# A change to a kernel

A Trainium2 kernel in raw Bass. Each change is traced through the code before it is run; then its result is given, and at the end why.

## The inputs

From the reference program:

~~~python
kernel_name = 'mk_flamingo_gated_d1_seqx_r4_356e8e'
~~~

The reference program's inputs, by name, type and shape:

~~~text
x: float32 [8, 256, 512]
ctx_2048: float32 [8, 256, 512]
g_xattn: float32 [1]
g_ffn: float32 [1]
L0_xattn_theta_w: float32 [128, 256]
L0_xattn_theta_b: float32 [128]
L0_xattn_phi_w: float32 [128, 256]
L0_xattn_phi_b: float32 [128]
L0_xattn_g_w: float32 [128, 256]
L0_xattn_g_b: float32 [128]
L0_xattn_ln_gamma: float32 [128, 512]
L0_xattn_ln_beta: float32 [128, 512]
L0_xattn_out_w: float32 [256, 128]
L0_xattn_out_b: float32 [256]
L0_ffn_Wg: float32 [8, 512, 512]
L0_ffn_Wu: float32 [8, 512, 512]
L0_ffn_Wd: float32 [8, 512, 512]
L0_ffn_Wr: float32 [512, 8]
L0_ffn_temperature: float32 [1]
~~~

## The kernel

This version passes the check below. Parts that the changes do not touch are left out, as marked.

~~~python
import math
from contextlib import ExitStack
import concourse.bass as bass
from concourse import mybir
F32 = mybir.dt.float32
F16 = mybir.dt.float16
U32 = mybir.dt.uint32
ALU = mybir.AluOpType
ACT = mybir.ActivationFunctionType
AX = mybir.AxisListType
ABSMAX = bass.bass_isa.ReduceOp.absmax
P = 128
LN_EPS = 1e-5
GOLDEN_CENTER = 1.0 / math.e
GOLDEN_LOWER = 0.5 - math.log(4.0 / 3.0)
ZONE_LOW = math.log(GOLDEN_LOWER / (1.0 - GOLDEN_LOWER))
EXPONENT_BITS = 0x7F800000
XSCALE = 1024.0
TOP = 2.0 ** 14
TINY = 2.0 ** -100
def build(nc, x, ctx_in, g_xattn, g_ffn, theta_w, theta_b, phi_w, phi_b, g_w, g_b, ln_gamma, ln_beta,
          out_w, out_b, Wg, Wu, Wd, Wr, temperature, out):
    NB, C, T = x.shape
    L = theta_w.shape[0]
    E, D, F = Wg.shape
    CT = C // P
    TT = T // P
    KD = D // P
    KF = F // P
    NT = NB * CT
    TB = 512
    TPB = TB // P
    NBLK = NB * C // TB
    STEPS = E * NBLK
    PAIR = 2 * NBLK
# ... lines 36 to 40 left out
    with ExitStack() as stack:
        def sb(name, shape, dt=F32):
            return stack.enter_context(nc.sbuf_tensor(name, shape, dt))
        def sem(name):
            return stack.enter_context(nc.semaphore(name))
        bank = [stack.enter_context(nc.psum_tensor(f"bank{i}", [P, 512], F32)) for i in range(8)]
# ... lines 47 to 53 left out
        gates = sb("gates", [P, 2])
        inv_temp = sb("inv_temp", [P, 1])
        logits = sb("logits", [P, NT, E])
        mix = sb("mix", [P, NT, E])
        wh1 = sb("wh1", [P, 3, KD, F], F16)
        wl1 = sb("wl1", [P, 3, KD, F], F16)
        def borrowed(of, w, tiles):
            return of[:, w:w + tiles // 2].rearrange("p w k n -> p (w k n)").bitcast(F32) \
                .rearrange("p (j t) -> p j t", t=T)
# ... lines 63 to 105 left out
        total = sb("total", [P, 6, NT])
# ... lines 107 to 110 left out
        silu = sb("silu", [P, 2, TB])
        hbuf = sb("hbuf", [P, KF, TB])
        hh = [sb(f"hh{i}", [P, KF, TB], F16) for i in range(2)]
        hl = [sb(f"hl{i}", [P, KF, TB], F16) for i in range(2)]
        ROUTER, WEIGHTS, HIDDEN = 0, 1, 3
        am = sb("am", [P, 5, 3])
        am_all = sb("am_all", [P, 5, 3])
        pow2 = sb("pow2", [P, 5, 3])
        scale = sb("scale", [P, 5, 3])
        unscale = sb("unscale", [P, 5, 3])
        ham = sb("ham", [P, KF])
# ... lines 122 to 131 left out
        ps_gate = [bank[0], bank[2]]
        ps_up = [bank[1], bank[3]]
        ps_down = [bank[4], bank[5], bank[6], bank[7]]
        const_ready = sem("const_ready")
# ... lines 136 to 142 left out
        projT_ready = sem("projT_ready")
# ... lines 144 to 155 left out
        theta_mm = sem("theta_mm")
# ... lines 157 to 183 left out
        acc_added = sem("acc_added")
# ... lines 185 to 194 left out
        logits_ready = sem("logits_ready")
# ... lines 196 to 200 left out
        route_z = sem("route_z")
        route_exp = sem("route_exp")
        route_step = sem("route_step")
        route_dist = sem("route_dist")
        route_w = sem("route_w")
        mix_ready = sem("mix_ready")
        w_loaded = sem("w_loaded")
        w_am = sem("w_am")
        w_am_all = sem("w_am_all")
        w_scaled = sem("w_scaled")
        wh_ready = sem("wh_ready")
        wl_ready = sem("wl_ready")
        gate_mm = sem("gate_mm")
        up_mm = sem("up_mm")
        silu_ready = sem("silu_ready")
        h_done = sem("h_done")
        ham_done = sem("ham_done")
        h_am = sem("h_am")
        h_am_all = sem("h_am_all")
        h_scaled = sem("h_scaled")
        hh_ready = sem("hh_ready")
        hl_ready = sem("hl_ready")
# ... lines 223 to 226 left out
        PROJ_LOADS, BIAS_LOADS, SMALL_LOADS = 4, 3, 8
        def at(i, turn):
            return isinstance(i, int) and i == turn
        def wait_apart(eng, signal, value):
            if not isinstance(value, int):
                value = eng.snap(value)
            eng.wait_ge(const_ready, 1)
            eng.wait_ge(signal, value)
        block = stack.enter_context(nc.Block())
        LOOP_FROM, LOOP_TO, LAST_TURN = 4, NB - 1, NB + 2
        def turns(eng, turn, after=lambda i: None):
            for i in range(-1, LOOP_FROM):
                turn(i, lambda k, i=i: 0 <= i - k < NB)
            with eng.Fori(LOOP_FROM, LOOP_TO) as i:
                turn(i, lambda k: True)
            for i in range(LOOP_TO, LAST_TURN + 1):
                turn(i, lambda k, i=i: 0 <= i - k < NB)
                after(i)
        def steps(eng, first, turn):
            first()
            with eng.Fori(0, E // 2 - 1) as m:
                for u in range(PAIR):
                    turn(m * PAIR + u, m * 2 + u // NBLK, u, True)
            m = E // 2 - 1
            for u in range(PAIR):
                turn(m * PAIR + u, m * 2 + u // NBLK, u, u < PAIR - 1)
        @block.sync
        def _(sp):
            def load_x(b):
                if not isinstance(b, int) or b >= 1:
                    wait_apart(sp, x_loaded, b * 16)
                sp.dma_start(acc[:, bass.ds(b * CT, CT), :], x_v[b]).then_inc(x_loaded, 16)
            def load_in2(b):
                if not isinstance(b, int) or b >= 1:
                    wait_apart(sp, theta_mm, b)
                    wait_apart(sp, res_ready, b * CT)
                sp.dma_start(in2[:, :, :], ctx_v[b]).then_inc(in2_loaded, 16)
            load_x(0)
            load_in2(0)
            sp.dma_start(proj_raw[:, 0:2, :], theta_w.rearrange("l (k p) -> l k p", p=P)).then_inc(proj_loaded, 16)
            sp.dma_start(proj_raw[:, 2:4, :], phi_w.rearrange("l (k p) -> l k p", p=P)).then_inc(proj_loaded, 16)
            sp.dma_start(proj_raw[:, 4:6, :], g_w.rearrange("l (k p) -> l k p", p=P)).then_inc(proj_loaded, 16)
            sp.dma_start(proj_raw[:, 6:8, :], out_w.rearrange("(k p) l -> p k l", p=P)).then_inc(proj_loaded, 16)
            load_x(1)
            sp.wait_ge(theta_mm, 1)
            for i in range(3):
                sp.dma_start(wraw[:, i], w_v[i][0]).then_inc(w_loaded, 16)
            with sp.Fori(1, NB - 1) as b:
                load_in2(b)
                load_x(b + 1)
            load_in2(NB - 1)
            with sp.Fori(1, E) as e:
                sp.wait_ge(wh_ready, e * 3)
                wait_apart(sp, wl_ready, e * 3)
                for i in range(3):
                    sp.dma_start(wraw[:, i], w_v[i][e]).then_inc(w_loaded, 16)
            for blk in range(NBLK):
                for t in range(TPB):
                    sp.wait_ge(combined, (STEPS - NBLK + blk) * TPB + t + 1)
                    n = blk * TPB + t
                    sp.dma_start(out_v[:, n, :], acc[:, n, :]).then_inc(stored, 16)
            sp.wait_ge(stored, 16 * NT)
        @block.gpsimd
        def _(pool):
            nc.gpsimd.memset(ident[:], 0.0).then_inc(ident_zero, 1)
            nc.gpsimd.memset(mean_w[:], 1.0 / P).then_inc(const_ready, 1)
            nc.gpsimd.memset(neg_half[:], -0.5).then_inc(const_ready, 1)
            pool.wait_ge(ident_zero, 1)
            nc.gpsimd.affine_select(out=ident[:], in_=ident[:], compare_op=ALU.not_equal, fill=1.0, base=0,
                                    pattern=[[-1, P]], channel_multiplier=1).then_inc(const_ready, 1)
            for e in range(E):
                nc.gpsimd.memset(rank[:, :, e], float(E - e)).then_inc(const_ready, 1)
            pool.wait_ge(const_ready, 3)
            def turn(i, has):
                if has(2):
                    pool.wait_ge(veh_ready, i - 2 + 1)
                    nc.gpsimd.tensor_tensor(rstdh[:], veh[:], neg_half[:, 0:1], ALU.pow).then_inc(rstdh_ready, 1)
                if has(0):
                    if at(i, 0):
                        pool.wait_ge(gates_ready, 1)
                        pool.wait_ge(small_loaded, 16 * SMALL_LOADS)
                    if has(1):
                        wait_apart(pool, res_added, i * CT)
                    wait_apart(pool, in2_loaded, i * 16 + 16)
                    for j in range(CT):
                        nc.gpsimd.tensor_scalar(res[:, j], in2[:, j], out_bc[:, j:j + 1], gates[:, 0:1],
                                                ALU.add, ALU.mult).then_inc(res_ready, 1)
                    pool.wait_ge(in1_ready, i * CT + CT)
                    for j in range(CT):
                        pool.wait_ge(res_ready, i * CT + j + 1)
                        a = acc[:, bass.ds(i * CT + j, 1), :].rearrange("p a t -> p (a t)")
                        nc.gpsimd.tensor_tensor(a, a, res[:, j], ALU.add).then_inc(res_added, 1)
                if has(-1):
                    pool.wait_ge(ve1_ready, i + 2)
                    nc.gpsimd.tensor_tensor(rstd1[:], ve1[:], neg_half[:], ALU.pow).then_inc(rstd1_ready, 1)
                if has(2):
                    pool.wait_ge(ve2_ready, i - 2 + 1)
                    nc.gpsimd.tensor_tensor(rstd2[:], ve2[:], neg_half[:], ALU.pow).then_inc(rstd2_ready, 1)
                if at(i, 0):
                    pool.wait_ge(wr_am, 1)
                    nc.gpsimd.partition_all_reduce(am_all[:, ROUTER, 0:1], am[:, ROUTER, 0:1], P, ABSMAX) \
                        .then_inc(wr_am_all, 1)
                if at(i, 1):
                    all_reduce_weights(0, 0)
            def all_reduce_weights(e, par):
                wait_apart(pool, w_am, e * 3 + 3)
                nc.gpsimd.partition_all_reduce(am_all[:, WEIGHTS + par, :], am[:, WEIGHTS + par, :], P, ABSMAX) \
                    .then_inc(w_am_all, 1)
            def all_reduce_hidden(s, hp):
                wait_apart(pool, h_am, s + 1)
                nc.gpsimd.partition_all_reduce(am_all[:, HIDDEN + hp, 0:1], am[:, HIDDEN, 0:1], P, ABSMAX) \
                    .then_inc(h_am_all, 1)
            def step_turn(s, e, u, more):
                if more:
                    all_reduce_hidden(s + 1, (u + 1) % 2)
                if u % NBLK == 0 and not at(e, E - 1):
                    all_reduce_weights(e + 1, (u // NBLK + 1) % 2)
            turns(pool, turn)
            steps(pool, lambda: all_reduce_hidden(0, 0), step_turn)
        def proj_w(which, k):
            return projT[:, 2 * which + k, :]
        @block.scalar
        def _(act):
# ... lines 350 to 364 left out
            def turn(i, has):
# ... lines 366 to 408 left out
                    if has(1):
                        act.wait_ge(tx_mm, i)
                    nc.scalar.copy(gx[:].rearrange("p a l -> p (a l)"), ps_gx[:]).then_inc(gx_ready, 1)
                if has(3):
                    for m in range(2):
                        act.wait_ge(xT_mm, (i - 3) * 2 + m + 1)
                        nc.scalar.activation(
# ... lines 416 to 419 left out
                    act.wait_ge(wr_scaled, 1)
                    nc.scalar.activation(wrh, wr_raw[:], ACT.Copy, scale=scale[:, ROUTER, 0:1]) \
                        .then_inc(wrh_ready, 1)
                if at(i, 2):
                    for w in range(3):
                        weights_high(0, 0, w)
            def weights_high(e, par, w):
                act.wait_ge(w_scaled, e + 1)
                nc.scalar.activation(wh[par][:, w], wraw[:, w], ACT.Copy, scale=scale[:, WEIGHTS + par, w:w + 1]) \
                    .then_inc(wh_ready, 1)
            act.wait_ge(bias_loaded, 16 * BIAS_LOADS)
            turns(act, turn)
            act.wait_ge(route_z, 1)
            nc.scalar.activation(plane[:, 1], plane[:, 0], ACT.Exp, scale=-1.0).then_inc(route_exp, 1)
            act.wait_ge(route_dist, 1)
            nc.scalar.activation(plane[:, 4], plane[:, 3], ACT.Exp, scale=-1.0 / 0.1).then_inc(route_exp, 1)
            nc.scalar.activation(plane[:, 5], plane[:, 3], ACT.Exp, scale=-1.0 / 0.3).then_inc(route_exp, 1)
            def silu_of(s, par):
                for f in range(KF):
                    act.wait_ge(gate_mm, s * KF + f + 1)
                    if not isinstance(s, int) or s * KF + f >= 2:
                        act.wait_ge(h_done, s * KF + f - 1)
                    nc.scalar.activation(silu[:, f % 2], ps_gate[f % 2][:], ACT.Silu, scale=unscale[:, WEIGHTS + par, 0:1]) \
                        .then_inc(silu_ready, 1)
            def hidden_high(s, hp):
                act.wait_ge(h_scaled, s + 1)
                nc.scalar.activation(hh[hp][:], hbuf[:], ACT.Copy, scale=scale[:, HIDDEN + hp, 0:1]) \
                    .then_inc(hh_ready, 1)
            def step_turn(s, e, u, more):
                last = at(e, E - 1)
                if more:
                    silu_of(s + 1, (u + 1) // NBLK % 2)
                    hidden_high(s + 1, (u + 1) % 2)
                if u % NBLK == 1 and not last:
                    act.wait_ge(gate_mm, s * KF + KF)
                    for w in range(3):
                        weights_high(e + 1, (u // NBLK + 1) % 2, w)
            steps(act, lambda: (silu_of(0, 0), hidden_high(0, 0)), step_turn)
        @block.vector
        def _(dve):
            def power_scale(slot, n, scaling, turn, extra):
                sl, seen = slice(0, n), turn * 4
                nc.vector.tensor_scalar(am_all[:, slot, sl], am_all[:, slot, sl], TINY, None, ALU.max) \
                    .then_inc(scaling, 1)
                dve.wait_ge(scaling, seen + 1)
                nc.vector.tensor_scalar(pow2[:, slot, sl].bitcast(U32), am_all[:, slot, sl].bitcast(U32),
                                        EXPONENT_BITS, None, ALU.bitwise_and).then_inc(scaling, 1)
                dve.wait_ge(scaling, seen + 2)
                nc.vector.reciprocal(scale[:, slot, sl], pow2[:, slot, sl]).then_inc(scaling, 1)
                nc.vector.tensor_scalar(unscale[:, slot, sl], pow2[:, slot, sl], extra / TOP, None, ALU.mult) \
                    .then_inc(scaling, 1)
                dve.wait_ge(scaling, seen + 4)
                return nc.vector.tensor_scalar(scale[:, slot, sl], scale[:, slot, sl], TOP, None, ALU.mult)
            def router_weights():
                nc.vector.reciprocal(inv_temp[:], gate_raw[:, 2:3]).then_inc(temp_ready, 1)
                nc.vector.tensor_reduce(am[:, 0, 0:1], wr_raw[:].rearrange("p k e -> p (k e)"), AX.X, ALU.max,
                                        apply_absolute_value=True).then_inc(wr_am, 1)
                dve.wait_ge(wr_am_all, 1)
                power_scale(ROUTER, 1, wr_scaling, 0, 1.0 / XSCALE).then_inc(wr_scaled, 1)
                dve.wait_ge(wr_scaled, 1)
                dve.wait_ge(wrh_ready, 1)
                nc.vector.scalar_tensor_tensor(wrl, wr_raw[:], scale[:, ROUTER, 0:1], wrh, ALU.mult,
                                               ALU.subtract).then_inc(wrl_ready, 1)
            def weights_max(e, par):
                dve.wait_ge(w_loaded, e * 48 + 48)
                for w in range(3):
                    nc.vector.tensor_reduce(am[:, WEIGHTS + par, w:w + 1], wraw[:, w].rearrange("p k n -> p (k n)"),
                                            AX.X, ALU.max, apply_absolute_value=True).then_inc(w_am, 1)
            def weights_scale(e, par):
                dve.wait_ge(w_am_all, e + 1)
                power_scale(WEIGHTS + par, 3, w_scaling, e, 1.0 / XSCALE).then_inc(w_scaled, 1)
            def weights_low(e, par, which=(0, 1, 2)):
                dve.wait_ge(w_scaled, e + 1)
                for w in which:
                    dve.wait_ge(wh_ready, e * 3 + w + 1)
                    nc.vector.scalar_tensor_tensor(
                        wl[par][:, w].rearrange("p k n -> p (k n)"), wraw[:, w].rearrange("p k n -> p (k n)"),
                        scale[:, WEIGHTS + par, w:w + 1], wh[par][:, w].rearrange("p k n -> p (k n)"),
                        ALU.mult, ALU.subtract).then_inc(wl_ready, 1)
            def turn(i, has):
                if has(2):
                    dve.wait_ge(var_mm, i - 1)
                    nc.vector.tensor_scalar(veh[:], ps_var, LN_EPS, None, ALU.add).then_inc(veh_ready, 1)
# ... lines 503 to 514 left out
                    dve.wait_ge(z1_done, i - 1)
                    nc.vector.scalar_tensor_tensor(z[:], z[:], rstdh[:], beta[:], ALU.mult, ALU.add) \
                        .then_inc(z2_done, 1)
                if has(0):
                    for j in range(TT):
                        dve.wait_ge(score_mm, i * TT + j + 1)
                        nc.vector.tensor_reduce(nmax[:, j:j + 1], ps_score[j][:], AX.X, ALU.max,
                                                negate=True).then_inc(rowmax_ready, 1)
                if has(-1):
                    wait_apart(dve, x_loaded, i * 16 + 32)
                    for j in range(CT):
                        a = acc[:, bass.ds((i + 1) * CT + j, 1), :].rearrange("p a t -> p (a t)")
# ... lines 527 to 549 left out
                        a = acc[:, bass.ds((i + 1) * CT + j, 1), :].rearrange("p a t -> p (a t)")
                        nc.vector.tensor_scalar(in1[:, j], a, mv1[:, j, 0:1], rstd1[:, j:j + 1], ALU.subtract,
                                                ALU.mult).then_inc(in1_ready, 1)
                if has(1):
                    dve.wait_ge(mu_mm, i)
                    nc.vector.tensor_copy(muh[:], ps_mu).then_inc(mu_read, 1)
                    dve.wait_ge(mu_read, i * 2 - 1)
# ... lines 557 to 594 left out
                    dve.wait_ge(small_loaded, 16 * SMALL_LOADS)
                    router_weights()
                if at(i, 1):
                    weights_max(0, 0)
                if at(i, 2):
                    weights_scale(0, 0)
                if at(i, 3):
                    weights_low(0, 0, (0, 1))
                if at(i, NB):
                    weights_low(0, 0, (2,))
            turns(dve, turn)
            count = [0]
            def link(ins):
                count[0] += 1
                ins.then_inc(route_step, 1)
                dve.wait_ge(route_step, count[0])
            def per_token(n):
                return total[:, n, :].unsqueeze(2).broadcast_to([P, NT, E])
            Z, EXPZ, INH, DIST, W, FB, T1, T2, M1, M2 = range(10)
            pl = [plane[:, n] for n in range(10)]
            dve.wait_ge(logits_ready, NB)
            dve.wait_ge(const_ready, 3 + E)
            nc.vector.tensor_scalar(pl[Z], logits[:], unscale[:, ROUTER, 0:1], inv_temp[:], ALU.mult, ALU.mult) \
                .then_inc(route_z, 1)
            dve.wait_ge(route_exp, 1)
            link(nc.vector.tensor_scalar(pl[EXPZ], pl[EXPZ], 1.0, None, ALU.add))
            link(nc.vector.reciprocal(pl[INH], pl[EXPZ]))
            link(nc.vector.tensor_scalar(pl[T2], pl[INH], GOLDEN_CENTER, None, ALU.subtract))
            nc.vector.scalar_tensor_tensor(pl[DIST], pl[T2], -1.0, pl[T2], ALU.mult, ALU.max) \
                .then_inc(route_dist, 1)
            dve.wait_ge(route_z, 1)
            link(nc.vector.tensor_scalar(pl[T1], pl[Z], ZONE_LOW, None, ALU.is_ge))
            link(nc.vector.scalar_tensor_tensor(pl[T1], pl[Z], 0.0, pl[T1], ALU.is_le, ALU.mult))
            dve.wait_ge(route_exp, 3)
            link(nc.vector.tensor_tensor(pl[W], pl[W], pl[T1], ALU.mult))
            link(nc.vector.reduce_sum(total[:, 0, :], pl[W], AX.X))
            link(nc.vector.tensor_scalar(total[:, 0, :], total[:, 0, :], 1e-8, None, ALU.is_lt))
            link(nc.vector.tensor_copy(pl[T1], pl[FB]))
            for m in (M1, M2):
                link(nc.vector.tensor_reduce(total[:, 1, :], pl[T1], AX.X, ALU.max))
                link(nc.vector.tensor_tensor(pl[T2], pl[T1], per_token(1), ALU.is_ge))
                link(nc.vector.tensor_tensor(pl[T2], pl[T2], rank[:], ALU.mult))
                link(nc.vector.tensor_reduce(total[:, 2, :], pl[T2], AX.X, ALU.max))
                link(nc.vector.tensor_tensor(pl[m], pl[T2], per_token(2), ALU.is_equal))
                link(nc.vector.scalar_tensor_tensor(pl[T1], pl[m], -2.0, pl[T1], ALU.mult, ALU.add))
            link(nc.vector.tensor_tensor(pl[M1], pl[M1], pl[M2], ALU.add))
            link(nc.vector.tensor_tensor(pl[FB], pl[FB], pl[M1], ALU.mult))
            link(nc.vector.reduce_sum(total[:, 1, :], pl[FB], AX.X))
            link(nc.vector.tensor_scalar(total[:, 1, :], total[:, 1, :], 1e-8, None, ALU.max))
            link(nc.vector.reciprocal(total[:, 2, :], total[:, 1, :]))
            link(nc.vector.tensor_tensor(pl[FB], pl[FB], per_token(2), ALU.mult))
            link(nc.vector.tensor_tensor(pl[FB], pl[FB], per_token(0), ALU.mult))
            link(nc.vector.tensor_scalar(total[:, 3, :], total[:, 0, :], -1.0, 1.0, ALU.mult, ALU.add))
            link(nc.vector.tensor_tensor(pl[W], pl[W], per_token(3), ALU.mult))
            link(nc.vector.tensor_tensor(pl[W], pl[W], pl[FB], ALU.add))
            link(nc.vector.reduce_sum(total[:, 1, :], pl[W], AX.X))
            link(nc.vector.tensor_scalar(total[:, 1, :], total[:, 1, :], 1e-8, None, ALU.max))
            link(nc.vector.reciprocal(total[:, 2, :], total[:, 1, :]))
            link(nc.vector.tensor_scalar(total[:, 2, :], total[:, 2, :], gates[:, 1:2], None, ALU.mult))
            nc.vector.tensor_tensor(mix[:], pl[W], per_token(2), ALU.mult).then_inc(mix_ready, 1)
            dve.wait_ge(mix_ready, 1)
            def hidden(s, par):
                for f in range(KF):
                    if f == 0 and (not isinstance(s, int) or s >= 1):
                        dve.wait_ge(hh_ready, s)
                        dve.wait_ge(hl_ready, s)
                    dve.wait_ge(up_mm, s * KF + f + 1)
                    dve.wait_ge(silu_ready, s * KF + f + 1)
                    nc.vector.scalar_tensor_tensor(hbuf[:, f], ps_up[f % 2][:], unscale[:, WEIGHTS + par, 1:2],
                                                   silu[:, f % 2], ALU.mult, ALU.mult).then_inc(h_done, 1)
                    dve.wait_ge(h_done, s * KF + f + 1)
                    nc.vector.tensor_reduce(ham[:, f:f + 1], hbuf[:, f], AX.X, ALU.max,
                                            apply_absolute_value=True).then_inc(ham_done, 1)
                dve.wait_ge(ham_done, s * KF + KF)
                nc.vector.tensor_reduce(am[:, HIDDEN, 0:1], ham[:], AX.X, ALU.max).then_inc(h_am, 1)
            def hidden_split(s, hp):
                dve.wait_ge(h_am_all, s + 1)
                power_scale(HIDDEN + hp, 1, h_scaling, s, XSCALE).then_inc(h_scaled, 1)
                dve.wait_ge(h_scaled, s + 1)
                dve.wait_ge(hh_ready, s + 1)
                nc.vector.scalar_tensor_tensor(
                    hl[hp][:].rearrange("p k n -> p (k n)"), hbuf[:].rearrange("p k n -> p (k n)"),
                    scale[:, HIDDEN + hp, 0:1], hh[hp][:].rearrange("p k n -> p (k n)"), ALU.mult, ALU.subtract) \
                    .then_inc(hl_ready, 1)
# ... lines 679 to 688 left out
                    nc.vector.scalar_tensor_tensor(a, ps_down[t][:], coef[:, hp, t:t + 1], a, ALU.mult, ALU.add) \
                        .then_inc(combined, 1)
            def first():
                hidden(0, 0)
                hidden_split(0, 0)
            def step_turn(s, e, u, more):
                last = at(e, E - 1)
                local, other = u % NBLK, (u // NBLK + 1) % 2
                if more:
                    hidden(s + 1, (u + 1) // NBLK % 2)
                if local == 1 and not last:
                    weights_scale(e + 1, other)
                if more:
                    hidden_split(s + 1, (u + 1) % 2)
                combine(s, e, u)
                if local == 0 and not last:
                    weights_max(e + 1, other)
                if local == 1 and not last:
                    weights_low(e + 1, other)
            steps(dve, first, step_turn)
        @block.tensor
        def _(pe):
            pe.wait_ge(const_ready, 3)
            pe.wait_ge(proj_loaded, 16 * PROJ_LOADS)
            for n in range(2):
                for a in range(4):
                    last = nc.tensor.transpose(ps_tr[n][:, a * P:(a + 1) * P], proj_raw[:, 4 * n + a, :], ident[:])
                last.then_inc(projT_mm, 1)
            pe.wait_ge(projT_ready, 2)
            def turn(i, has):
                if has(0):
                    pe.wait_ge(in2_loaded, i * 16 + 16)
# ... lines 721 to 759 left out
                        pe.wait_ge(probT_odd if j % 2 else probT_even, (i - 1) * 2 + j // 2 + 1)
                        last = nc.tensor.matmul(ps_tx[:], gx[:, j, :], probT[:, j], start=(j == 0), stop=(j == TT - 1))
                    last.then_inc(tx_mm, 1)
                if has(0):
                    pe.wait_ge(exp_done, i * TT + 1)
                    for j in range(TT):
                        for k in range(CT):
# ... lines 767 to 785 left out
                if has(2):
                    pe.wait_ge(hid_ready, i - 1)
                    for j in range(CT):
# ... lines 789 to 791 left out
                            pe.wait_ge(gx_ready, i + 1)
                        if has(3):
                            pe.wait_ge(acc_added, (i - 3) * CT + j + 1)
                        nc.tensor.matmul(ps_out[j][:], out_wT(j), hid[:], start=True, stop=True).then_inc(out_mm, 1)
                if has(3):
                    pe.wait_ge(xl_ready, (i - 2) * 2)
                    if has(1):
# ... lines 799 to 813 left out
            def out_wT(j):
                return projT[:, 6 + j, :]
            def gate_up(s, e, blk, par, tiles=range(KF)):
                tok = slice(blk * TB, (blk + 1) * TB)
                if blk == 0:
                    pe.wait_ge(wh_ready, e * 3 + 3)
                    pe.wait_ge(wl_ready, e * 3 + 3)
                for f in tiles:
                    cols = slice(f * P, (f + 1) * P)
                    for w, ps, done, used in ((0, ps_gate, gate_mm, silu_ready), (1, ps_up, up_mm, h_done)):
                        if not isinstance(s, int) or s * KF + f >= 2:
                            pe.wait_ge(used, s * KF + f - 1)
                        for k in range(KD):
                            a, b = wh[par][:, w, k, cols], wl[par][:, w, k, cols]
                            nc.tensor.matmul(ps[f % 2][:], a, xh[:, k, tok], start=(k == 0), stop=False)
                            nc.tensor.matmul(ps[f % 2][:], a, xl[:, k, tok], start=False, stop=False)
                            last = nc.tensor.matmul(ps[f % 2][:], b, xh[:, k, tok], start=False, stop=(k == KD - 1))
                        last.then_inc(done, 1)
            def down(s, hp, par):
                if at(s, STEPS - 1):
                    pe.wait_ge(combined, s * TPB)
                pe.wait_ge(hh_ready, s + 1)
                pe.wait_ge(hl_ready, s + 1)
                for t in range(TPB):
                    rows = slice(t * P, (t + 1) * P)
                    for k in range(KF):
                        a, b = hh[hp][:, k, rows], hl[hp][:, k, rows]
                        nc.tensor.matmul(ps_down[t][:], a, wh[par][:, 2, k, :], start=(k == 0), stop=False)
                        nc.tensor.matmul(ps_down[t][:], a, wl[par][:, 2, k, :], start=False, stop=False)
                        last = nc.tensor.matmul(ps_down[t][:], b, wh[par][:, 2, k, :], start=False,
                                                stop=(k == KF - 1))
                    last.then_inc(down_mm, 1)
            def step_turn(s, e, u, more):
                if more:
                    n = u + 1
                    gate_up(s + 1, e + (1 if n % NBLK == 0 else 0), n % NBLK, n // NBLK % 2)
                down(s, u % 2, u // NBLK % 2)
            def after(i):
                if at(i, NB):
                    pe.wait_ge(exp_done, NB * TT)
                    gate_up(0, 0, 0, 0, range(0, 1))
                if at(i, NB + 1):
                    pe.wait_ge(acc_added, NB * CT)
                    gate_up(0, 0, 0, 0, range(1, 2))
            turns(pe, turn, after)
            steps(pe, lambda: gate_up(0, 0, 0, 0, range(2, KF)), step_turn)
_INS = ['x', 'ctx_2048', 'g_xattn', 'g_ffn', 'L0_xattn_theta_w', 'L0_xattn_theta_b', 'L0_xattn_phi_w',
        'L0_xattn_phi_b', 'L0_xattn_g_w', 'L0_xattn_g_b', 'L0_xattn_ln_gamma', 'L0_xattn_ln_beta',
        'L0_xattn_out_w', 'L0_xattn_out_b', 'L0_ffn_Wg', 'L0_ffn_Wu', 'L0_ffn_Wd', 'L0_ffn_Wr',
        'L0_ffn_temperature']
def kernel(**inputs):
# ... lines 865 to 869 left out
    for name in _INS:
        a = _np.ascontiguousarray(inputs[name])
        arrays[f"in_{name}_dram"] = a
        args.append(nc.dram_tensor(f"in_{name}_dram", a.shape, mybir.dt.from_np(a.dtype), kind="ExternalInput").ap())
    args.append(nc.dram_tensor("out_0_dram", inputs['x'].shape, F32, kind="ExternalOutput").ap())
# ... lines 875 to 878 left out
~~~

## The check

Each version is built for the chip and then run in the instruction-level simulator with its race detector on. The run must end, and the outputs must be finite and agree with the reference within bounds. A version can fail by a data race, a semaphore race, a deadlock, NaN or inf, wrong values, a read of memory that it has not written, or a refusal by the build. The simulator fills memory that was never written with NaN and refuses most reads of bytes that still belong to an earlier tile.

## Change 1, to the kernel above

~~~diff
--- before.py
+++ after.py
@@ -202,7 +202,6 @@
         route_exp = sem("route_exp")
         route_step = sem("route_step")
         route_dist = sem("route_dist")
-        route_w = sem("route_w")
         mix_ready = sem("mix_ready")
         w_loaded = sem("w_loaded")
         w_am = sem("w_am")
@@ -242,13 +241,13 @@
             for i in range(LOOP_TO, LAST_TURN + 1):
                 turn(i, lambda k, i=i: 0 <= i - k < NB)
                 after(i)
-        def steps(eng, first, turn):
+        def steps(eng, first, turn, done=0):
             first()
             with eng.Fori(0, E // 2 - 1) as m:
-                for u in range(PAIR):
-                    turn(m * PAIR + u, m * 2 + u // NBLK, u, True)
+                for u in range(done, done + PAIR):
+                    turn(m * PAIR + u, m * 2 + u // NBLK, u % PAIR, True)
             m = E // 2 - 1
-            for u in range(PAIR):
+            for u in range(done, PAIR):
                 turn(m * PAIR + u, m * 2 + u // NBLK, u, u < PAIR - 1)
         @block.sync
         def _(sp):
@@ -268,10 +267,11 @@
             sp.dma_start(proj_raw[:, 4:6, :], g_w.rearrange("l (k p) -> l k p", p=P)).then_inc(proj_loaded, 16)
             sp.dma_start(proj_raw[:, 6:8, :], out_w.rearrange("(k p) l -> p k l", p=P)).then_inc(proj_loaded, 16)
             load_x(1)
-            sp.wait_ge(theta_mm, 1)
+            load_in2(1)
+            load_x(2)
             for i in range(3):
                 sp.dma_start(wraw[:, i], w_v[i][0]).then_inc(w_loaded, 16)
-            with sp.Fori(1, NB - 1) as b:
+            with sp.Fori(2, NB - 1) as b:
                 load_in2(b)
                 load_x(b + 1)
             load_in2(NB - 1)
@@ -326,7 +326,7 @@
                     pool.wait_ge(wr_am, 1)
                     nc.gpsimd.partition_all_reduce(am_all[:, ROUTER, 0:1], am[:, ROUTER, 0:1], P, ABSMAX) \
                         .then_inc(wr_am_all, 1)
-                if at(i, 1):
+                if at(i, 2):
                     all_reduce_weights(0, 0)
             def all_reduce_weights(e, par):
                 wait_apart(pool, w_am, e * 3 + 3)
@@ -409,6 +409,8 @@
                     if has(1):
                         act.wait_ge(tx_mm, i)
                     nc.scalar.copy(gx[:].rearrange("p a l -> p (a l)"), ps_gx[:]).then_inc(gx_ready, 1)
+                if at(i, 3):
+                    weights_high(0, 0, 0)
                 if has(3):
                     for m in range(2):
                         act.wait_ge(xT_mm, (i - 3) * 2 + m + 1)
@@ -420,27 +422,33 @@
                     act.wait_ge(wr_scaled, 1)
                     nc.scalar.activation(wrh, wr_raw[:], ACT.Copy, scale=scale[:, ROUTER, 0:1]) \
                         .then_inc(wrh_ready, 1)
-                if at(i, 2):
-                    for w in range(3):
-                        weights_high(0, 0, w)
+                if at(i, 3):
+                    weights_high(0, 0, 1)
+                if at(i, LOOP_TO):
+                    weights_high(0, 0, 2)
             def weights_high(e, par, w):
                 act.wait_ge(w_scaled, e + 1)
                 nc.scalar.activation(wh[par][:, w], wraw[:, w], ACT.Copy, scale=scale[:, WEIGHTS + par, w:w + 1]) \
                     .then_inc(wh_ready, 1)
+            def silu_of(s, par, f):
+                act.wait_ge(gate_mm, s * KF + f + 1)
+                if not isinstance(s, int) or s * KF + f >= 2:
+                    act.wait_ge(h_done, s * KF + f - 1)
+                nc.scalar.activation(silu[:, f % 2], ps_gate[f % 2][:], ACT.Silu, scale=unscale[:, WEIGHTS + par, 0:1]) \
+                    .then_inc(silu_ready, 1)
+            def after(i):
+                if at(i, NB):
+                    silu_of(0, 0, 0)
+                    silu_of(0, 0, 1)
+                if at(i, NB + 1):
+                    silu_of(0, 0, 2)
             act.wait_ge(bias_loaded, 16 * BIAS_LOADS)
-            turns(act, turn)
+            turns(act, turn, after)
             act.wait_ge(route_z, 1)
             nc.scalar.activation(plane[:, 1], plane[:, 0], ACT.Exp, scale=-1.0).then_inc(route_exp, 1)
             act.wait_ge(route_dist, 1)
             nc.scalar.activation(plane[:, 4], plane[:, 3], ACT.Exp, scale=-1.0 / 0.1).then_inc(route_exp, 1)
             nc.scalar.activation(plane[:, 5], plane[:, 3], ACT.Exp, scale=-1.0 / 0.3).then_inc(route_exp, 1)
-            def silu_of(s, par):
-                for f in range(KF):
-                    act.wait_ge(gate_mm, s * KF + f + 1)
-                    if not isinstance(s, int) or s * KF + f >= 2:
-                        act.wait_ge(h_done, s * KF + f - 1)
-                    nc.scalar.activation(silu[:, f % 2], ps_gate[f % 2][:], ACT.Silu, scale=unscale[:, WEIGHTS + par, 0:1]) \
-                        .then_inc(silu_ready, 1)
             def hidden_high(s, hp):
                 act.wait_ge(h_scaled, s + 1)
                 nc.scalar.activation(hh[hp][:], hbuf[:], ACT.Copy, scale=scale[:, HIDDEN + hp, 0:1]) \
@@ -448,13 +456,14 @@
             def step_turn(s, e, u, more):
                 last = at(e, E - 1)
                 if more:
-                    silu_of(s + 1, (u + 1) // NBLK % 2)
+                    for f in range(KF):
+                        silu_of(s + 1, (u + 1) // NBLK % 2, f)
                     hidden_high(s + 1, (u + 1) % 2)
                 if u % NBLK == 1 and not last:
                     act.wait_ge(gate_mm, s * KF + KF)
                     for w in range(3):
                         weights_high(e + 1, (u // NBLK + 1) % 2, w)
-            steps(act, lambda: (silu_of(0, 0), hidden_high(0, 0)), step_turn)
+            steps(act, lambda: (silu_of(0, 0, 3), hidden_high(0, 0)), step_turn)
         @block.vector
         def _(dve):
             def power_scale(slot, n, scaling, turn, extra):
@@ -480,9 +489,9 @@
                 dve.wait_ge(wrh_ready, 1)
                 nc.vector.scalar_tensor_tensor(wrl, wr_raw[:], scale[:, ROUTER, 0:1], wrh, ALU.mult,
                                                ALU.subtract).then_inc(wrl_ready, 1)
-            def weights_max(e, par):
+            def weights_max(e, par, which=(0, 1, 2)):
                 dve.wait_ge(w_loaded, e * 48 + 48)
-                for w in range(3):
+                for w in which:
                     nc.vector.tensor_reduce(am[:, WEIGHTS + par, w:w + 1], wraw[:, w].rearrange("p k n -> p (k n)"),
                                             AX.X, ALU.max, apply_absolute_value=True).then_inc(w_am, 1)
             def weights_scale(e, par):
@@ -496,6 +505,26 @@
                         wl[par][:, w].rearrange("p k n -> p (k n)"), wraw[:, w].rearrange("p k n -> p (k n)"),
                         scale[:, WEIGHTS + par, w:w + 1], wh[par][:, w].rearrange("p k n -> p (k n)"),
                         ALU.mult, ALU.subtract).then_inc(wl_ready, 1)
+            def hidden(s, par, f):
+                if f == 0 and (not isinstance(s, int) or s >= 1):
+                    dve.wait_ge(hh_ready, s)
+                    dve.wait_ge(hl_ready, s)
+                dve.wait_ge(up_mm, s * KF + f + 1)
+                dve.wait_ge(silu_ready, s * KF + f + 1)
+                nc.vector.scalar_tensor_tensor(hbuf[:, f], ps_up[f % 2][:], unscale[:, WEIGHTS + par, 1:2],
+                                               silu[:, f % 2], ALU.mult, ALU.mult).then_inc(h_done, 1)
+                dve.wait_ge(h_done, s * KF + f + 1)
+                nc.vector.tensor_reduce(ham[:, f:f + 1], hbuf[:, f], AX.X, ALU.max,
+                                        apply_absolute_value=True).then_inc(ham_done, 1)
+                if f == KF - 1:
+                    dve.wait_ge(ham_done, s * KF + KF)
+                    nc.vector.tensor_reduce(am[:, HIDDEN, 0:1], ham[:], AX.X, ALU.max).then_inc(h_am, 1)
+            def after(i):
+                if at(i, NB):
+                    weights_low(0, 0, (2,))
+                    hidden(0, 0, 0)
+                if at(i, NB + 1):
+                    hidden(0, 0, 2)
             def turn(i, has):
                 if has(2):
                     dve.wait_ge(var_mm, i - 1)
@@ -515,11 +544,15 @@
                     dve.wait_ge(z1_done, i - 1)
                     nc.vector.scalar_tensor_tensor(z[:], z[:], rstdh[:], beta[:], ALU.mult, ALU.add) \
                         .then_inc(z2_done, 1)
+                if at(i, NB + 1):
+                    hidden(0, 0, 1)
                 if has(0):
                     for j in range(TT):
                         dve.wait_ge(score_mm, i * TT + j + 1)
                         nc.vector.tensor_reduce(nmax[:, j:j + 1], ps_score[j][:], AX.X, ALU.max,
                                                 negate=True).then_inc(rowmax_ready, 1)
+                if at(i, 3):
+                    weights_scale(0, 0)
                 if has(-1):
                     wait_apart(dve, x_loaded, i * 16 + 32)
                     for j in range(CT):
@@ -550,6 +583,8 @@
                         a = acc[:, bass.ds((i + 1) * CT + j, 1), :].rearrange("p a t -> p (a t)")
                         nc.vector.tensor_scalar(in1[:, j], a, mv1[:, j, 0:1], rstd1[:, j:j + 1], ALU.subtract,
                                                 ALU.mult).then_inc(in1_ready, 1)
+                if at(i, LOOP_TO):
+                    weights_low(0, 0, (1,))
                 if has(1):
                     dve.wait_ge(mu_mm, i)
                     nc.vector.tensor_copy(muh[:], ps_mu).then_inc(mu_read, 1)
@@ -595,14 +630,12 @@
                     dve.wait_ge(small_loaded, 16 * SMALL_LOADS)
                     router_weights()
                 if at(i, 1):
-                    weights_max(0, 0)
+                    weights_max(0, 0, (0, 1))
                 if at(i, 2):
-                    weights_scale(0, 0)
+                    weights_max(0, 0, (2,))
                 if at(i, 3):
-                    weights_low(0, 0, (0, 1))
-                if at(i, NB):
-                    weights_low(0, 0, (2,))
-            turns(dve, turn)
+                    weights_low(0, 0, (0,))
+            turns(dve, turn, after)
             count = [0]
             def link(ins):
                 count[0] += 1
@@ -612,61 +645,51 @@
                 return total[:, n, :].unsqueeze(2).broadcast_to([P, NT, E])
             Z, EXPZ, INH, DIST, W, FB, T1, T2, M1, M2 = range(10)
             pl = [plane[:, n] for n in range(10)]
-            dve.wait_ge(logits_ready, NB)
-            dve.wait_ge(const_ready, 3 + E)
-            nc.vector.tensor_scalar(pl[Z], logits[:], unscale[:, ROUTER, 0:1], inv_temp[:], ALU.mult, ALU.mult) \
-                .then_inc(route_z, 1)
-            dve.wait_ge(route_exp, 1)
-            link(nc.vector.tensor_scalar(pl[EXPZ], pl[EXPZ], 1.0, None, ALU.add))
-            link(nc.vector.reciprocal(pl[INH], pl[EXPZ]))
-            link(nc.vector.tensor_scalar(pl[T2], pl[INH], GOLDEN_CENTER, None, ALU.subtract))
-            nc.vector.scalar_tensor_tensor(pl[DIST], pl[T2], -1.0, pl[T2], ALU.mult, ALU.max) \
-                .then_inc(route_dist, 1)
-            dve.wait_ge(route_z, 1)
-            link(nc.vector.tensor_scalar(pl[T1], pl[Z], ZONE_LOW, None, ALU.is_ge))
-            link(nc.vector.scalar_tensor_tensor(pl[T1], pl[Z], 0.0, pl[T1], ALU.is_le, ALU.mult))
-            dve.wait_ge(route_exp, 3)
-            link(nc.vector.tensor_tensor(pl[W], pl[W], pl[T1], ALU.mult))
-            link(nc.vector.reduce_sum(total[:, 0, :], pl[W], AX.X))
-            link(nc.vector.tensor_scalar(total[:, 0, :], total[:, 0, :], 1e-8, None, ALU.is_lt))
-            link(nc.vector.tensor_copy(pl[T1], pl[FB]))
-            for m in (M1, M2):
+            def route_distances():
+                dve.wait_ge(logits_ready, NB)
+                dve.wait_ge(const_ready, 3 + E)
+                nc.vector.tensor_scalar(pl[Z], logits[:], unscale[:, ROUTER, 0:1], inv_temp[:], ALU.mult, ALU.mult) \
+                    .then_inc(route_z, 1)
+                dve.wait_ge(route_exp, 1)
+                link(nc.vector.tensor_scalar(pl[EXPZ], pl[EXPZ], 1.0, None, ALU.add))
+                link(nc.vector.reciprocal(pl[INH], pl[EXPZ]))
+                link(nc.vector.tensor_scalar(pl[T2], pl[INH], GOLDEN_CENTER, None, ALU.subtract))
+                nc.vector.scalar_tensor_tensor(pl[DIST], pl[T2], -1.0, pl[T2], ALU.mult, ALU.max) \
+                    .then_inc(route_dist, 1)
+            def route_zone():
+                dve.wait_ge(route_z, 1)
+                link(nc.vector.tensor_scalar(pl[T1], pl[Z], ZONE_LOW, None, ALU.is_ge))
+                link(nc.vector.scalar_tensor_tensor(pl[T1], pl[Z], 0.0, pl[T1], ALU.is_le, ALU.mult))
+                dve.wait_ge(route_exp, 3)
+                link(nc.vector.tensor_tensor(pl[W], pl[W], pl[T1], ALU.mult))
+                link(nc.vector.reduce_sum(total[:, 0, :], pl[W], AX.X))
+                link(nc.vector.tensor_scalar(total[:, 0, :], total[:, 0, :], 1e-8, None, ALU.is_lt))
+                link(nc.vector.tensor_copy(pl[T1], pl[FB]))
+            def route_top(m):
                 link(nc.vector.tensor_reduce(total[:, 1, :], pl[T1], AX.X, ALU.max))
                 link(nc.vector.tensor_tensor(pl[T2], pl[T1], per_token(1), ALU.is_ge))
                 link(nc.vector.tensor_tensor(pl[T2], pl[T2], rank[:], ALU.mult))
                 link(nc.vector.tensor_reduce(total[:, 2, :], pl[T2], AX.X, ALU.max))
                 link(nc.vector.tensor_tensor(pl[m], pl[T2], per_token(2), ALU.is_equal))
                 link(nc.vector.scalar_tensor_tensor(pl[T1], pl[m], -2.0, pl[T1], ALU.mult, ALU.add))
-            link(nc.vector.tensor_tensor(pl[M1], pl[M1], pl[M2], ALU.add))
-            link(nc.vector.tensor_tensor(pl[FB], pl[FB], pl[M1], ALU.mult))
-            link(nc.vector.reduce_sum(total[:, 1, :], pl[FB], AX.X))
-            link(nc.vector.tensor_scalar(total[:, 1, :], total[:, 1, :], 1e-8, None, ALU.max))
-            link(nc.vector.reciprocal(total[:, 2, :], total[:, 1, :]))
-            link(nc.vector.tensor_tensor(pl[FB], pl[FB], per_token(2), ALU.mult))
-            link(nc.vector.tensor_tensor(pl[FB], pl[FB], per_token(0), ALU.mult))
-            link(nc.vector.tensor_scalar(total[:, 3, :], total[:, 0, :], -1.0, 1.0, ALU.mult, ALU.add))
-            link(nc.vector.tensor_tensor(pl[W], pl[W], per_token(3), ALU.mult))
-            link(nc.vector.tensor_tensor(pl[W], pl[W], pl[FB], ALU.add))
-            link(nc.vector.reduce_sum(total[:, 1, :], pl[W], AX.X))
-            link(nc.vector.tensor_scalar(total[:, 1, :], total[:, 1, :], 1e-8, None, ALU.max))
-            link(nc.vector.reciprocal(total[:, 2, :], total[:, 1, :]))
-            link(nc.vector.tensor_scalar(total[:, 2, :], total[:, 2, :], gates[:, 1:2], None, ALU.mult))
-            nc.vector.tensor_tensor(mix[:], pl[W], per_token(2), ALU.mult).then_inc(mix_ready, 1)
-            dve.wait_ge(mix_ready, 1)
-            def hidden(s, par):
-                for f in range(KF):
-                    if f == 0 and (not isinstance(s, int) or s >= 1):
-                        dve.wait_ge(hh_ready, s)
-                        dve.wait_ge(hl_ready, s)
-                    dve.wait_ge(up_mm, s * KF + f + 1)
-                    dve.wait_ge(silu_ready, s * KF + f + 1)
-                    nc.vector.scalar_tensor_tensor(hbuf[:, f], ps_up[f % 2][:], unscale[:, WEIGHTS + par, 1:2],
-                                                   silu[:, f % 2], ALU.mult, ALU.mult).then_inc(h_done, 1)
-                    dve.wait_ge(h_done, s * KF + f + 1)
-                    nc.vector.tensor_reduce(ham[:, f:f + 1], hbuf[:, f], AX.X, ALU.max,
-                                            apply_absolute_value=True).then_inc(ham_done, 1)
-                dve.wait_ge(ham_done, s * KF + KF)
-                nc.vector.tensor_reduce(am[:, HIDDEN, 0:1], ham[:], AX.X, ALU.max).then_inc(h_am, 1)
+            def route_fallback():
+                link(nc.vector.tensor_tensor(pl[M1], pl[M1], pl[M2], ALU.add))
+                link(nc.vector.tensor_tensor(pl[FB], pl[FB], pl[M1], ALU.mult))
+                link(nc.vector.reduce_sum(total[:, 1, :], pl[FB], AX.X))
+                link(nc.vector.tensor_scalar(total[:, 1, :], total[:, 1, :], 1e-8, None, ALU.max))
+                link(nc.vector.reciprocal(total[:, 2, :], total[:, 1, :]))
+                link(nc.vector.tensor_tensor(pl[FB], pl[FB], per_token(2), ALU.mult))
+                link(nc.vector.tensor_tensor(pl[FB], pl[FB], per_token(0), ALU.mult))
+            def route_mix():
+                link(nc.vector.tensor_scalar(total[:, 3, :], total[:, 0, :], -1.0, 1.0, ALU.mult, ALU.add))
+                link(nc.vector.tensor_tensor(pl[W], pl[W], per_token(3), ALU.mult))
+                link(nc.vector.tensor_tensor(pl[W], pl[W], pl[FB], ALU.add))
+                link(nc.vector.reduce_sum(total[:, 1, :], pl[W], AX.X))
+                link(nc.vector.tensor_scalar(total[:, 1, :], total[:, 1, :], 1e-8, None, ALU.max))
+                link(nc.vector.reciprocal(total[:, 2, :], total[:, 1, :]))
+                link(nc.vector.tensor_scalar(total[:, 2, :], total[:, 2, :], gates[:, 1:2], None, ALU.mult))
+                nc.vector.tensor_tensor(mix[:], pl[W], per_token(2), ALU.mult).then_inc(mix_ready, 1)
+                dve.wait_ge(mix_ready, 1)
             def hidden_split(s, hp):
                 dve.wait_ge(h_am_all, s + 1)
                 power_scale(HIDDEN + hp, 1, h_scaling, s, XSCALE).then_inc(h_scaled, 1)
@@ -689,13 +712,27 @@
                     nc.vector.scalar_tensor_tensor(a, ps_down[t][:], coef[:, hp, t:t + 1], a, ALU.mult, ALU.add) \
                         .then_inc(combined, 1)
             def first():
-                hidden(0, 0)
+                route_distances()
+                hidden(0, 0, 3)
+                route_zone()
                 hidden_split(0, 0)
+                hidden(1, 0, 0)
+                route_top(M1)
+                hidden(1, 0, 1)
+                route_top(M2)
+                hidden(1, 0, 2)
+                route_fallback()
+                hidden(1, 0, 3)
+                hidden_split(1, 1)
+                route_mix()
+                combine(0, 0, 0)
+                weights_max(1, 1)
             def step_turn(s, e, u, more):
                 last = at(e, E - 1)
                 local, other = u % NBLK, (u // NBLK + 1) % 2
                 if more:
-                    hidden(s + 1, (u + 1) // NBLK % 2)
+                    for f in range(KF):
+                        hidden(s + 1, (u + 1) // NBLK % 2, f)
                 if local == 1 and not last:
                     weights_scale(e + 1, other)
                 if more:
@@ -705,7 +742,7 @@
                     weights_max(e + 1, other)
                 if local == 1 and not last:
                     weights_low(e + 1, other)
-            steps(dve, first, step_turn)
+            steps(dve, first, step_turn, 1)
         @block.tensor
         def _(pe):
             pe.wait_ge(const_ready, 3)
@@ -714,7 +751,7 @@
                 for a in range(4):
                     last = nc.tensor.transpose(ps_tr[n][:, a * P:(a + 1) * P], proj_raw[:, 4 * n + a, :], ident[:])
                 last.then_inc(projT_mm, 1)
-            pe.wait_ge(projT_ready, 2)
+            pe.wait_ge(projT_ready, 1)
             def turn(i, has):
                 if has(0):
                     pe.wait_ge(in2_loaded, i * 16 + 16)
@@ -760,6 +797,8 @@
                         pe.wait_ge(probT_odd if j % 2 else probT_even, (i - 1) * 2 + j // 2 + 1)
                         last = nc.tensor.matmul(ps_tx[:], gx[:, j, :], probT[:, j], start=(j == 0), stop=(j == TT - 1))
                     last.then_inc(tx_mm, 1)
+                if at(i, 0):
+                    pe.wait_ge(projT_ready, 2)
                 if has(0):
                     pe.wait_ge(exp_done, i * TT + 1)
                     for j in range(TT):
@@ -792,6 +831,8 @@
                             pe.wait_ge(gx_ready, i + 1)
                         if has(3):
                             pe.wait_ge(acc_added, (i - 3) * CT + j + 1)
+                        if at(i, NB + 1):
+                            pe.wait_ge(h_done, 2)
                         nc.tensor.matmul(ps_out[j][:], out_wT(j), hid[:], start=True, stop=True).then_inc(out_mm, 1)
                 if has(3):
                     pe.wait_ge(xl_ready, (i - 2) * 2)
@@ -816,8 +857,8 @@
             def gate_up(s, e, blk, par, tiles=range(KF)):
                 tok = slice(blk * TB, (blk + 1) * TB)
                 if blk == 0:
-                    pe.wait_ge(wh_ready, e * 3 + 3)
-                    pe.wait_ge(wl_ready, e * 3 + 3)
+                    pe.wait_ge(wh_ready, e * 3 + 2)
+                    pe.wait_ge(wl_ready, e * 3 + 2)
                 for f in tiles:
                     cols = slice(f * P, (f + 1) * P)
                     for w, ps, done, used in ((0, ps_gate, gate_mm, silu_ready), (1, ps_up, up_mm, h_done)):
@@ -829,9 +870,13 @@
                             nc.tensor.matmul(ps[f % 2][:], a, xl[:, k, tok], start=False, stop=False)
                             last = nc.tensor.matmul(ps[f % 2][:], b, xh[:, k, tok], start=False, stop=(k == KD - 1))
                         last.then_inc(done, 1)
-            def down(s, hp, par):
+            def down(s, e, u):
+                hp, par = u % 2, u // NBLK % 2
                 if at(s, STEPS - 1):
                     pe.wait_ge(combined, s * TPB)
+                if u % NBLK == 0:
+                    pe.wait_ge(wh_ready, e * 3 + 3)
+                    pe.wait_ge(wl_ready, e * 3 + 3)
                 pe.wait_ge(hh_ready, s + 1)
                 pe.wait_ge(hl_ready, s + 1)
                 for t in range(TPB):
@@ -847,16 +892,19 @@
                 if more:
                     n = u + 1
                     gate_up(s + 1, e + (1 if n % NBLK == 0 else 0), n % NBLK, n // NBLK % 2)
-                down(s, u % 2, u // NBLK % 2)
+                down(s, e, u)
             def after(i):
-                if at(i, NB):
+                if at(i, NB - 1):
                     pe.wait_ge(exp_done, NB * TT)
                     gate_up(0, 0, 0, 0, range(0, 1))
+                if at(i, NB):
+                    pe.wait_ge(acc_added, (NB - 1) * CT)
+                    gate_up(0, 0, 0, 0, range(1, 2))
                 if at(i, NB + 1):
-                    pe.wait_ge(acc_added, NB * CT)
-                    gate_up(0, 0, 0, 0, range(1, 2))
+                    gate_up(0, 0, 0, 0, range(2, 3))
             turns(pe, turn, after)
-            steps(pe, lambda: gate_up(0, 0, 0, 0, range(2, KF)), step_turn)
+            pe.wait_ge(acc_added, NB * CT)
+            steps(pe, lambda: gate_up(0, 0, 0, 0, range(3, KF)), step_turn)
 _INS = ['x', 'ctx_2048', 'g_xattn', 'g_ffn', 'L0_xattn_theta_w', 'L0_xattn_theta_b', 'L0_xattn_phi_w',
         'L0_xattn_phi_b', 'L0_xattn_g_w', 'L0_xattn_g_b', 'L0_xattn_ln_gamma', 'L0_xattn_ln_beta',
         'L0_xattn_out_w', 'L0_xattn_out_b', 'L0_ffn_Wg', 'L0_ffn_Wu', 'L0_ffn_Wd', 'L0_ffn_Wr',
~~~

### Trace

1. Hunks in order.
- `route_w` semaphore deleted.
- `steps` gains `done`: the trip range shifts, and `u % PAIR` is passed.
- SP: `load_in2(1)` and `load_x(2)` come before the `wraw` loads, the bare `theta_mm` wait goes, and the Fori starts at 2.
- Pool: `all_reduce_weights(0, 0)` moves from turn 1 to turn 2.
- ACT: `weights_high(0,0,·)` is split over turns 3, 3 and NB-1; `silu_of` is per f; a new `after` issues f=0,1 after turn NB and f=2 after NB+1.
- DVE: `weights_max`, `weights_scale` and `weights_low` are spread over turns; `hidden` is per f, with f=0 after NB, f=1 inside turn NB+1 and f=2 after NB+1; routing is cut into functions, interleaved with `hidden(0,0,3)` and all of `hidden(1,…)`; `steps(dve, first, step_turn, 1)`.
- PE: `projT_ready` is split 1 then 2; `h_done` 2 is awaited before `ps_out` in turn NB+1; `gate_up` waits for two weights and `down` for the third; early gate tiles move one turn earlier; `acc_added` NB*CT moves after the turns.

2. `route_w`: does a printed line use it? None does. A user in a left-out line would be a name error, but no printed line shows one.

3. `steps` with done=1. Trip m=0 gives u=1..PAIR, so s=1..PAIR; at u=PAIR, e = 0+2 and `u % PAIR` = 0, which is step PAIR of expert 2. Trip m=1 starts at s=PAIR+1. The last m = E/2-1 runs u=1..PAIR-1, and its u=0 was the previous trip's last. Step 0 must be in `first`: it holds hidden(1), `hidden_split(1, 1)`, `combine(0, 0, 0)` and `weights_max(1, 1)`, the same work as step_turn(0). Every step occurs once.

4. SP: could the weights load too early or hang? `load_in2(1)` waits `theta_mm` 1, so the removed wait is still implied. It also waits `res_ready` CT, produced in Pool's turn 0, which needs no weights. x(2) waits `x_loaded` 32. DVE first needs `w_loaded` 48 at the end of turn 1. The Fori then does b=2 on, so no load is lost or doubled.

5. Weight preparation. DVE increments `w_am` by 2 at the end of turn 1 and by 1 at the end of turn 2. Pool waits for 3 at the end of its turn 2, when its other turn-2 work is issued, so DVE turn 2 is not blocked by it. DVE `weights_scale` in turn 3 waits `w_am_all` 1. ACT's `weights_high(0,0,0)` sits after the gx copy and waits `w_scaled` 1; before that point DVE needs scores of turn 3, which precede the gx copy. `weights_low` (0) waits `wh_ready` 1, (1) waits 2 in turn NB-1, and (2) waits 3 after NB, raised by ACT at the end of turn NB-1. Each count is reached by an earlier producer.

6. `gate_up` with `e * 3 + 2`: ACT and DVE produce w=0,1,2 in order, and gate/up read only w=0,1. `down` reads w=2 and waits `e * 3 + 3` at `u % NBLK == 0`. SP reloads `wraw` only at `wh_ready` and `wl_ready` 3. Closed. `xh` for block 0: PE waits `xl_ready` (i-2)*2 in turn NB-1, which is NB-3 batches, and 512 tokens lie in the first batches.

7. Banks 0 and 1: f=0 is written after turn NB-1, gated by `exp_done` NB*TT. It stays until `hidden(0,0,0)` after DVE turn NB. Could PE turn NB overwrite it? Turns NB+1 and NB+2 already coexisted with f=0 in the passing kernel. Only the has(1) work of turn NB is new company, `ps_tx` and `ps_mu` among it. The bank map is left out, so `ps_tx` and `ps_mu` cannot be placed. A gx still unread is covered if the partly printed `pe.wait_ge(gx_ready, i + 1)` runs in turn NB-1, where value NB fits. No fault is printed; this stays the main uncertainty.

8. Banks 2 and 3: f=1 is written after PE turn NB, behind `acc_added` (NB-1)*CT, so `ps_out` of all earlier batches has been read. The last batch's `ps_out` is written in turn NB+1. Would it hit live f=1? `pe.wait_ge(h_done, 2)` stands before the matmul; `h_done` 2 comes from `hidden(0,0,1)`, which itself waited `silu_ready` 2, so both banks are consumed. f=3 later rewrites them after `acc_added` NB*CT and `h_done` 2. The transposes of turn NB+1 are the has(3) kind that turn NB+2 formerly ran with f=1 resident.

9. Does that wait close a cycle? PE in turn NB+1 needs DVE's `hidden(0,0,1)`. DVE reaches it after `z2_done` work, then needs `up_mm` 2 (PE after NB) and `silu_ready` 2 (ACT after NB, needing only `gate_mm` 2). ACT's f=1 has no `h_done` wait since 1 < 2. DVE's after(NB) `hidden(0,0,0)` needs `up_mm` 1 and `silu_ready` 1. The variance for the last batch is needed at the top of DVE turn NB+1; its PE producer is left out, but the `hid_ready` wait already puts it before `ps_out`. No printed cycle.

10. f=2: PE after NB+1 waits `silu_ready` 1 and `h_done` 1; ACT waits `gate_mm` 3 and `h_done` 1; DVE waits count 3 of each. f=3: PE waits 2 and 2, ACT waits `h_done` 2. Silu slots 0 and 1 are released by those same waits. `hidden(0,0,3)` implies KF=4: `ham_done` 4, one `h_am`.

11. Routing interleave. ACT after its turns waits `route_z`, exp, `route_dist`, two exps, then silu f=3. DVE issues `route_distances`, which raises `route_dist`, before `hidden(0,0,3)`, so ACT gets past. `route_zone` waits `route_exp` 3. Planes and `total` are not touched by hidden, and each dependent pair still has `link`. `mix` is awaited before combine(0).

12. Hidden(1) before `combine(0)`: hidden(1,0,0) waits `hh_ready` 1 and `hl_ready` 1, so `hbuf` is free. `am` HIDDEN is rewritten only after `h_am_all` 1, awaited in `hidden_split(0, 0)`. PE `down(0)` needs `hl_ready` 1, after `logits_ready` was awaited. `down(1)` follows `gate_up(2)`, whose f=3 waits `h_done` 10, issued after `combine(0)`; so `ps_down` is safe. Combine's coefficients are left out.

13. `projT_ready` 1: theta and phi read projT 0..3, the first group; g and out read 4..7 after the new wait for 2 in turn 0. DVE has no printed copy of projT outside turns, so the copies are presumably in ACT's left-out prologue, in order; `ps_tr[1]` sharing a bank with theta cannot be checked.

14. Weighing: every printed count is reached, and every reuse has a wait. The riskiest access is `ps_out` of the last batch over f=1, closed by `pe.wait_ge(h_done, 2)`. Residual risk lies in the unseen bank map for turn NB and `ps_tr[1]`. The forecast is a pass.

Verdict before the run: it passes the check (chance of passing: 73 in 100).

### Result

The version passed the check.

## Why change 1 passed

A near version failed with a semaphore race:

~~~text
SemaphoreRace: DVE (I-1213) waits for semaphore $171 w_loaded >= 16, which can be met by SP (I-69) (incremented it to 16) and also by SP (I-71) (incremented it to 48): on hardware the wait may pass after either.
~~~

From that version to this one:

~~~diff
--- before.py
+++ after.py
@@ -491,6 +491,6 @@
                                                ALU.subtract).then_inc(wrl_ready, 1)
             def weights_max(e, par, which=(0, 1, 2)):
+                dve.wait_ge(w_loaded, e * 48 + 48)
                 for w in which:
-                    dve.wait_ge(w_loaded, (e * 3 + w + 1) * 16)
                     nc.vector.tensor_reduce(am[:, WEIGHTS + par, w:w + 1], wraw[:, w].rearrange("p k n -> p (k n)"),
                                             AX.X, ALU.max, apply_absolute_value=True).then_inc(w_am, 1)
~~~

The change splits `weights_max(0, 0)` into `(0, 1)` in turn 1 and `(2,)` in turn 2. SP issues three loads into `wraw` back to back, each adding 16 to the one semaphore `w_loaded`. The easiest break is to wait for only the loads that the half in hand reads.

The line that keeps it right is `dve.wait_ge(w_loaded, e * 48 + 48)`, still ahead of `for w in which`. For expert 0 it asks for 48, which only all three loads together reach. Expert 1's loads wait for `wh_ready` 3 and `wl_ready` 3, after DVE has read `wraw`, so they cannot fill that count early.

The near version moved the wait into the loop as `(e * 3 + w + 1) * 16`. At e=0, w=0 that is 16, and the message says that SP's I-69 (to 16) and I-71 (to 48) can both meet it. The message supplies the checker's rule. The DMA page gives the chip's reason: when DMAs in flight share a semaphore, a partial count does not say whose data has landed.

If `ps_out` shares banks with gate tile f=1, which the left-out bank map does not show, the reuse is held by `pe.wait_ge(h_done, 2)` before the last batch's `ps_out`; no run without that line is shown.

The trace in hindsight. Steps 3, 5, 8 and 9 carried the forecast, and their counts recompute. Step 4 noted `w_loaded` 48 but never asked why a partial count would be unsafe, so the near version's risk went unexamined.

Step 11 is false in "each dependent pair still has `link`": `pl[Z]` into `pl[T1]` is ordered by `route_z`, and `pl[DIST]` into `pl[W]` and `pl[FB]` by `route_dist` and then `route_exp` 3.

Steps 6, 7, 8, 9 and 13 leaned partly on left-out lines: the token split, the bank map, `acc_added`'s producer, the variance matmul and the projT copies. The pass settles the doubts over turn NB and `ps_tr[1]` for the simulator only.

To carry over. When a reduction over several loads is split into parts, check that the wait still counts every load on their shared semaphore whose increment is ordered neither after the wait nor after the increments it counts, and that later loads into the same bytes cannot start before the reads.
